# A change to a kernel

A Trainium2 kernel in raw Bass. Each change is traced through the code before it is run; then its result is given, and at the end why.

## The inputs

The reference program's inputs, by name, type and shape:

~~~text
x: float32 [64, 32, 512]
itok_B_0_7: int32 [64]
itok_B_2182_4065: int32 [64]
_lenS: int32 [64]
L0_cond_W_sess: float32 [8, 32, 64]
L0_cond_b_sess: float32 [8, 64]
L0_cond_W2: float32 [64, 32]
L0_cond_b2: float32 [32]
L0_ffn_A: float32 [4, 16, 512]
L0_ffn_B: float32 [4, 512, 16]
L0_ffn_Wr: float32 [4, 512]
L1_cond_W: float32 [512, 512]
L1_cond_Wr: float32 [8, 512]
L1_cond_A: float32 [8, 16, 512]
L1_cond_B: float32 [8, 512, 16]
L1_ffn_W_base: float32 [512, 512]
L1_ffn_b_base: float32 [512]
L1_ffn_enc0: float32 [32, 512]
L1_ffn_enc1: float32 [8, 512]
L1_ffn_coefs0: float32 [3, 512, 32]
L1_ffn_coefs1: float32 [3, 512, 8]
L1_ffn_mask0: bool [3, 512, 32]
L1_ffn_mask1: bool [3, 512, 8]
~~~

## The kernel

This version passes the check below. Parts that the changes do not touch are left out, as marked.

~~~python
from contextlib import ExitStack
import numpy as np
import concourse.bass as bass
from concourse import mybir
class Tile:
    def __init__(self, n, c, ring, total):
        self.n, self.c, self.ring, self.total = n, c, ring, total
        self.slot = c % ring
    def __add__(self, d):
        return Tile(self.n, self.c + d, self.ring, self.total)
    def __sub__(self, d):
        return self + (-d)
# ... lines 13 to 15 left out
    def count(self, per_tile=1, more=0):
        if self.n is None:
            return per_tile * self.c + more
        return self.n * (per_tile * self.ring) + (per_tile * self.c + more)
    def round(self, per_round, more=0):
        if self.n is None:
            return per_round * (self.c // self.ring) + more
        return self.n * per_round + (per_round * (self.c // self.ring) + more)
    def after(self, d):
        return self.n is not None or self.c >= d
def run_tiles(eng, ring, total, first, last, body):
    head = 2 * ring - 1
    rounds = (total - 2 - head) // ring
    stop = head + rounds * ring
    for c in range(first, head):
        body(Tile(None, c, ring, total))
    with eng.Fori(0, rounds) as n:
        for c in range(head, head + ring):
            body(Tile(n, c, ring, total))
    for c in range(stop, last + 1):
        body(Tile(None, c, ring, total))
def adaln_ffn(nc, x, session_ids, seq_lens, channel_counts, W_sess, b_sess, W2, b2, A0, B0, Wr0,
              W, Wr1, A1, B1, W_base, b_base, enc0, enc1, coefs0, coefs1, mask0, mask1, dft, out):
    fp32, f32r = mybir.dt.float32, mybir.dt.float32r
    i32, u8 = mybir.dt.int32, mybir.dt.uint8
    ALU = mybir.AluOpType
    ACT = mybir.ActivationFunctionType
    X = mybir.AxisListType.X
    ds = bass.ds
    NB, C, T = x.shape
    S, _, H = W_sess.shape
    P = 128
    QB = P // C
    NT = NB // QB
    NC = T // P
    E0, R = A0.shape[0], A0.shape[1]
    E1 = A1.shape[0]
    D = T
    K0, K1 = E0 * R, E1 * R
    NM = K0 + E0
    R0, R1 = enc0.shape[0], enc1.shape[0]
    RE = R0 + R1
    NE = coefs0.shape[0]
    L1C = K1 + E1
    NX = L1C + D
    HX = NX // 2
    OA = HX - L1C
    LANG_BIAS, SCALE0, SCALE1, NEG = 5.0, 4.0, 2.0, -3.0e38
# ... lines 64 to 66 left out
    with ctx:
        def sb(name, shape, dt=fp32):
            return ctx.enter_context(nc.sbuf_tensor(name, shape, dt))
        def sem(name):
            return ctx.enter_context(nc.semaphore(name))
        bank = [ctx.enter_context(nc.psum_tensor(f"bank{k}", [P, 512], fp32)) for k in range(8)]
        ident = sb("ident", [P, P])
        delta = sb("delta", [P, C])
# ... lines 75 to 81 left out
        rev1 = sb("rev1", [P, E1])
        lane1 = sb("lane1", [P, E1])
        id_b = sb("id_b", [P, NB], i32)
        cc_b = sb("cc_b", [P, NB], i32)
        sl_b = sb("sl_b", [P, NB], i32)
        id_tok = sb("id_tok", [P, NT])
# ... lines 88 to 100 stand in the diff
        routers = sb("routers", [NM + E1, D])
        routersT = sb("routersT", [P, NC, NM + E1])
        w_nat = sb("w_nat", [P, NC, D])
# ... lines 104 to 117 stand in the diff
        mxh = sb("mxh", [P, NC, NX], f32r)
        mxl = sb("mxl", [P, NC, NX], f32r)
        bmh = sb("bmh", [P, NX], f32r)
        bml = sb("bml", [P, NX], f32r)
# ... lines 122 to 124 left out
        xn = sb("xn", [P, 2, T])
        xh = [sb(f"xh{k}", [P, T], f32r) for k in range(2)]
        xl = [sb(f"xl{k}", [P, T], f32r) for k in range(2)]
        wbh = [sb(f"wbh{k}", [P, QB, H], f32r) for k in range(2)]
        wbl = [sb(f"wbl{k}", [P, QB, H], f32r) for k in range(2)]
        hact = sb("hact", [P, 2, 2, T])
        ysum = sb("ysum", [P, 2, NC, QB, C])
        y0 = sb("y0", [P, 2, NC, QB, C])
        mid = sb("mid", [P, NT, NM])
        r0 = [sb(f"r0_{k}", [P, NT, E0]) for k in range(7)]
        s0 = [sb(f"s0_{k}", [P, NT]) for k in range(8)]
        gates0 = sb("gates0", [P, NT, E0])
# ... lines 137 to 140 left out
        gm = sb("gm", [P, 3, 2, K0])
        gmt = [sb(f"gmt{k}", [P, P], f32r) for k in range(3)]
# ... lines 143 to 145 left out
        r1 = [sb(f"r1_{k}", [P, E1]) for k in range(8)]
        s1 = [sb(f"s1_{k}", [P, 1]) for k in range(9)]
        o_sb = sb("o_sb", [P, 3, D])
        lens_in, sess_in, bsess_in, w2_in, b2_in = map(sem, ("lens_in", "sess_in", "bsess_in", "w2_in", "b2_in"))
        routers_in, coef_in, dft_in, enc_in = map(sem, ("routers_in", "coef_in", "dft_in", "enc_in"))
# ... lines 151 to 158 stand in the diff
        xh_ready, xl_ready, wb_ready = sem("xh_ready"), sem("xl_ready"), sem("wb_ready")
        a_done, h_ready = sem("a_done"), sem("h_ready")
        y_done, ysum_ready, y0_ready = sem("y_done"), sem("ysum_ready"), sem("y0_ready")
        mid_done, mid_saved = sem("mid_done"), sem("mid_saved")
        g_done, g_saved, wb_done, wb_saved = sem("g_done"), sem("g_saved"), sem("wb_done"), sem("wb_saved")
        a1t_done, a1t_saved, m1_done, m1_saved = sem("a1t_done"), sem("a1t_saved"), sem("m1_done"), sem("m1_saved")
        mx_ready, mxh_ready, mxl_ready, wr1_saved = sem("mx_ready"), sem("mxh_ready"), sem("mxl_ready"), sem("wr1_saved")
        m2_done, m2h_ready, m2l_ready = sem("m2_done"), sem("m2h_ready"), sem("m2l_ready")
        bm_done, bmh_ready, bml_ready = sem("bm_done"), sem("bmh_ready"), sem("bml_ready")
        route0, gap0_ready, exp0_ready, gates0_ready = sem("route0"), sem("gap0_ready"), sem("exp0_ready"), sem("gates0_ready")
        x2_in = [sem(f"x2_in{k}") for k in range(3)]
        xt_done, xth_ready, xtl_ready = sem("xt_done"), sem("xth_ready"), sem("xtl_ready")
        gm_ready, gmt_done, gmth_ready, gmtl_ready = sem("gm_ready"), sem("gmt_done"), sem("gmth_ready"), sem("gmtl_ready")
        l1_done, route1, gap1_ready, exp1_ready = sem("l1_done"), sem("route1"), sem("gap1_ready"), sem("exp1_ready")
        gh_ready, ght_done, ghth_ready, ghtl_ready = sem("gh_ready"), sem("ght_done"), sem("ghth_ready"), sem("ghtl_ready")
        out_done, out_saved, half_saved, gate1 = sem("out_done"), sem("out_saved"), sem("half_saved"), sem("gate1")
        stored = [sem(f"stored{k}") for k in range(3)]
# ... lines 176 to 181 stand in the diff
            sp.dma_start(id_b[:, :], session_ids.partition_broadcast(P)).then_inc(lens_in, 16)
            sp.dma_start(cc_b[:, :], channel_counts.partition_broadcast(P)).then_inc(lens_in, 16)
            sp.dma_start(sl_b[:, :], seq_lens.partition_broadcast(P)).then_inc(lens_in, 16)
            sp.dma_start(w_sess[:, :, :], W_sess.rearrange("(j s) c h -> (s c) j h", j=2)).then_inc(sess_in, 16)
            sp.dma_start(routers[0:K0, :], A0.rearrange("e r t -> (e r) t")).then_inc(routers_in, 16)
            sp.dma_start(routers[K0:NM, :], Wr0).then_inc(routers_in, 16)
            sp.dma_start(routers[NM:NM + E1, :], Wr1).then_inc(routers_in, 16)
            def load(t):
                if not t.real:
                    return
                if t.after(2):
                    sp.wait_ge(xl_ready, t.count(1, -1))
# ... lines 194 to 206 left out
            def step(t):
                load2(t + 2)
                store(t - 2)
# ... lines 210 to 213 left out
        def _(pool):
# ... lines 215 to 233 left out
            g.affine_select(out=quad[:, :], in_=quad[:, :], compare_op=ALU.is_ge, fill=0.0,
                            base=0, pattern=[[-C, QB]], channel_multiplier=1).then_inc(zeroed, 1)
            pool.wait_ge(zeroed, 4 + QB)
            g.affine_select(out=quad[:, :], in_=quad[:, :], compare_op=ALU.is_ge, fill=0.0,
                            base=C - 1, pattern=[[C, QB]], channel_multiplier=-1).then_inc(zeroed, 1)
            g.affine_select(out=ident[:, :], in_=ident[:, :], compare_op=ALU.not_equal, fill=1.0,
                            base=0, pattern=[[-1, P]], channel_multiplier=1).then_inc(ident_ready, 1)
            g.memset(w2_blk[:, :], 0.0).then_inc(zeroed, 1)
            g.memset(enc[:, :], 0.0).then_inc(zeroed, 1)
            g.memset(wsum[:, :, :], 0.0).then_inc(zeroed, 1)
            pool.wait_ge(zeroed, 8 + QB)
            pool.dma_start(w2_blk[0:H, 0:C], W2).then_inc(w2_in, 16)
# ... lines 246 to 270 stand in the diff
                pool.wait_ge(ysum_ready, t.count(1, 1))
                if t.after(2):
                    pool.wait_ge(mid_done, t.count(1, -1))
                g.tensor_tensor(y0[:, t.slot, :, :, :], ysum[:, t.slot, :, :, :],
# ... lines 275 to 316 stand in the diff
                    act.wait_ge(a_done, t.count(2, j + 1))
                    if t.after(2) and j == 0:
# ... lines 319 to 347 stand in the diff
                    if u.after(3):
# ... lines 349 to 364 stand in the diff
            v = nc.vector
            dve.wait_ge(consts, 5)
            v.tensor_scalar(quad_tmp[:, 0:1], p_col[:, :], float(C), None, ALU.is_ge).then_inc(prep, 1)
            dve.wait_ge(prep, 1)
            for q in range(2, QB):
                src, dst = (quad_tmp[:, q % 2:q % 2 + 1], quad_tmp[:, (q + 1) % 2:(q + 1) % 2 + 1])
                if q == QB - 1:
                    dst = quad_no[:, :]
                v.scalar_tensor_tensor(dst, p_col[:, :], float(C * q), src, ALU.is_ge, ALU.add).then_inc(prep, 1)
                dve.wait_ge(prep, q)
            v.scalar_tensor_tensor(in_quad[:, :], quad_no[:, :], -float(C), p_col[:, :], ALU.mult, ALU.add).then_inc(prep, 1)
            dve.wait_ge(lens_in, 48)
            for j in range(2):
                v.tensor_scalar(id_eq[:, j, :], id_b[:, :], -float(j * S // 2), quad_no[:, :], ALU.add,
                                ALU.is_equal).then_inc(prep, 1)
# ... lines 380 to 421 stand in the diff
                if u.real:
                    dve.wait_ge(xh_ready, u.count(1, 1))
                    v.tensor_tensor(xl[u.slot][:, :], xn[:, u.slot, :], xh[u.slot][:, :].bitcast(fp32),
                                    ALU.subtract).then_inc(xl_ready, 1)
                u = t - 1
                if u.real:
                    dve.wait_ge(y_done, u.count(1, 1))
                    if u.after(2):
                        dve.wait_ge(y0_ready, u.count(1, -1))
                    v.tensor_tensor(ysum[:, u.slot, :, :, :].rearrange("p k b c -> p (k b) c"),
                                    bank_y[u.slot][:, :].rearrange("p (n c) -> p n c", c=C),
                                    b2_b[:, :].unsqueeze(1).to_broadcast([P, NC * QB, C]), ALU.add).then_inc(ysum_ready, 1)
                u = t - 2
                if u.real:
                    dve.wait_ge(mid_done, u.count(1, 1))
                    v.tensor_copy(mid[:, ds(u.count(), 1), :].squeeze(1), bank_mid[:, 0:NM]).then_inc(mid_saved, 1)
            run_tiles(dve, 2, NT, -1, NT + 1, step)
            done = [0]
            def then(ins, s):
                done[0] += 1
                ins.then_inc(s, 1)
                dve.wait_ge(s, done[0])
# ... lines 444 to 447 left out
            def over(s):
                return s[:, :].unsqueeze(2).to_broadcast(wide)
            def first_max(values, top, eq, ranked, best, hot):
                then(v.tensor_reduce(top[:, :], values, X, ALU.max), route0)
                then(v.tensor_tensor(eq[:, :, :], values, over(top), ALU.is_equal), route0)
                then(v.tensor_tensor(ranked[:, :, :], eq[:, :, :], rev, ALU.mult), route0)
                then(v.tensor_reduce(best[:, :], ranked[:, :, :], X, ALU.max), route0)
                then(v.tensor_tensor(hot[:, :, :], ranked[:, :, :], over(best), ALU.is_equal), route0)
            first_max(logits, s0[0], r0[0], r0[1], s0[1], r0[2])
# ... lines 457 to 467 stand in the diff
            dve.wait_ge(a1t_saved, 1)
            dve.wait_ge(wr1_saved, 1)
            for d in range(NC):
                dve.wait_ge(m1_saved, d + 1)
                diag = mx[:, d, L1C + d * P:L1C + (d + 1) * P]
                v.tensor_tensor(diag, diag, ident[:, :], ALU.add).then_inc(mx_ready, 1)
            for d in range(NC):
                dve.wait_ge(mxh_ready, d + 1)
                v.tensor_tensor(mxl[:, d, :], mx[:, d, :], mxh[:, d, :].bitcast(fp32), ALU.subtract).then_inc(mxl_ready, 1)
            dve.wait_ge(m2h_ready, 1)
# ... lines 478 to 488 stand in the diff
                n = [0]
                def then1(ins):
# ... lines 491 to 497 stand in the diff
                then1(v.scalar_tensor_tensor(w, l, top, rev1[:, :], ALU.is_equal, ALU.mult))
                then1(v.tensor_reduce(best, w, X, ALU.max))
                then1(v.tensor_scalar(hot1, w, best, None, ALU.is_equal))
# ... lines 501 to 524 stand in the diff
                                bank_1[:, 0:K1].rearrange("p (e r) -> p e r", e=E1),
                                gate.unsqueeze(2).to_broadcast([P, E1, R]), ALU.mult).then_inc(gh_ready, 1)
            def step2(t):
                u = t - 1
                if u.real:
                    route(u)
                u = t + 1
                if u.real:
# ... lines 533 to 545 stand in the diff
                    if u.after(3):
                        dve.wait_ge(stored[u.slot], u.round(16))
# ... lines 548 to 575 stand in the diff
            mm(bank[7][:, 0:NB], b_sess2[:, :, :].rearrange("s a h -> s (a h)"), one_hot[:, :],
               start=True, stop=True).then_inc(hbias_done, 1)
            pe.wait_ge(routers_in, 48)
            pe.wait_ge(ident_ready, 1)
            n = NM + E1
# ... lines 581 to 621 stand in the diff
                last = mm(bank[5][:, :], wsum[:, k, :], dft_sb[:, k, :], start=(k == 0), stop=(k == NC - 1))
            last.then_inc(g_done, 1)
            pe.wait_ge(wbase_in, 16)
            pe.wait_ge(enc_in, 32)
            pe.wait_ge(g_saved, 1)
            for m in range(NC):
                if m >= 2:
                    pe.wait_ge(wb_saved, m - 1)
                mm(bank[6 + m % 2][:, :], enc[:, m * P:(m + 1) * P], g_t[:, :], start=True, stop=False)
                for k in range(NC):
                    last = mm(bank[6 + m % 2][:, k * P:(k + 1) * P], wbase_nat[:, k, m * P:(m + 1) * P], ident[:, :],
                              start=False, stop=(k == NC - 1))
                last.then_inc(wb_done, 1)
            pe.wait_ge(a1_in, 16)
# ... lines 636 to 641 stand in the diff
                for m in range(NC):
                    last = mm(bank[d][:, :], w_nat[:, m, d * P:(d + 1) * P], wb_t[:, m, :], start=(m == 0), stop=(m == NC - 1))
                last.then_inc(m1_done, 1)
            pe.wait_ge(b_scaled, 3)
            pe.wait_ge(mid_saved, NT)
            for m in range(NC):
                last = mm(bank[4][:, :], b1_scaled[:, m, :], wb_t[:, m, :], start=(m == 0), stop=(m == NC - 1))
            last.then_inc(m2_done, 1)
            pe.wait_ge(mx_ready, NC)
# ... lines 651 to 662 stand in the diff
                    pe.wait_ge(x2_in[u.slot], u.round(16, 16))
                    if u.after(1):
                        pe.wait_ge(xtl_ready, u.count())
# ... lines 666 to 671 stand in the diff
                    b_0, b_1 = slots[u.slot]
                    for lhs, rhs in ((ght_h, m2h), (ght_h, m2l), (ght_l, m2h)):
                        mm(b_0[:, L1C:HX], lhs[u.slot][:, :], rhs[:, 0:OA], start=False, stop=False, skip_group_check=True)
                        last = mm(b_1[:, 0:HX], lhs[u.slot][:, :], rhs[:, OA:D], start=False, stop=False, skip_group_check=True)
# ... lines 676 to 681 stand in the diff
                    for k in range(NC):
                        for part, (lhs, rhs) in enumerate(((xth, mxh), (xth, mxl), (xtl, mxh))):
                            for h in range(2):
                                mm(slots[u.slot][h][:, 0:HX], lhs[u.slot][:, k, :], rhs[:, k, h * HX:(h + 1) * HX],
                                   start=(k == 0 and part == 0), stop=False)
# ... lines 687 to 710 stand in the diff
        "L1_ffn_b_base", "L1_ffn_enc0", "L1_ffn_enc1", "L1_ffn_coefs0", "L1_ffn_coefs1", "L1_ffn_mask0", "L1_ffn_mask1"]
def half_irfft(n):
    t = np.arange(n)
# ... lines 714 to 734 left out
~~~

## The check

Each version is built for the chip and then run in the instruction-level simulator with its race detector on. The run must end, and the outputs must be finite and agree with the reference within bounds. A version can fail by a data race, a semaphore race, a deadlock, NaN or inf, wrong values, a read of memory that it has not written, or a refusal by the build. The simulator fills memory that was never written with NaN and refuses most reads of bytes that still belong to an earlier tile.

## Change 1, to the kernel above

~~~diff
--- before.py
+++ after.py
@@ -88,13 +88,12 @@
         t_mask = sb("t_mask", [P, NC, NB])
         id_eq = sb("id_eq", [P, 2, NB])
         id_sel = sb("id_sel", [P, 2, NB])
-        select = sb("select", [P, 2 * NB, C])
+        select = sb("select", [P, 2 * NB, C], f32r)
         one_hot = sb("one_hot", [S, NB])
         w_sess = sb("w_sess", [P, 2, H])
+        w_sess2 = sb("w_sess2", [P, 2, 2, H], f32r)
         b_sess2 = sb("b_sess2", [S, 2, H])
-        w_sel = sb("w_sel", [P, NT, H])
-        w_selh = sb("w_selh", [P, NT, H], f32r)
-        w_sell = sb("w_sell", [P, NT, H])
+        w_sel = sb("w_sel", [P, NT, 2, H])
         h_bias = sb("h_bias", [P, NB // 2])
         w2_blk = sb("w2_blk", [P, 2 * C])
         b2_b = sb("b2_b", [P, C])
@@ -104,14 +103,14 @@
         wbase_nat = sb("wbase_nat", [P, NC, D])
         dft_sb = sb("dft_sb", [P, NC, D])
         enc = sb("enc", [P, D])
-        coef = sb("coef", [P, NE, NC, RE])
-        mask = sb("mask", [P, NE, NC, RE], u8)
+        coef = sb("coef", [P, NE * NC, RE])
+        mask = sb("mask", [P, NE * NC, RE], u8)
         wsum = sb("wsum", [P, NC, P])
         g_t = sb("g_t", [P, D])
         wb_t = sb("wb_t", [P, NC, D])
         a1_nat = sb("a1_nat", [P, D])
-        b1_t = sb("b1_t", [P, NC, K1])
-        b0_t = sb("b0_t", [P, NC, K0])
+        b1_t = sb("b1_t", [P, E1 * NC, R])
+        b0_t = sb("b0_t", [P, E0 * NC, R])
         b0_dup = sb("b0_dup", [P, NC, 2, K0])
         b1_scaled = sb("b1_scaled", [P, NC, K1])
         mx = sb("mx", [P, NC, NX])
@@ -151,8 +150,9 @@
         wbase_in, w_in, a1_in, b1_in, b0_in, bias_in = map(sem, ("wbase_in", "w_in", "a1_in", "b1_in", "b0_in", "bias_in"))
         zeroed, consts, ident_ready = sem("zeroed"), sem("consts"), sem("ident_ready")
         prep, select_ready, bias_hot = sem("prep"), sem("select_ready"), sem("bias_hot")
+        id_sel_ready = sem("id_sel_ready")
         wsel_done, hbias_done, routers_done = sem("wsel_done"), sem("hbias_done"), sem("routers_done")
-        wsel_saved, wsel_split, hbias_saved = sem("wsel_saved"), sem("wsel_split"), sem("hbias_saved")
+        wsess_split, wsel_saved, hbias_saved = sem("wsess_split"), sem("wsel_saved"), sem("hbias_saved")
         routersT_saved, wsum_ready, b_scaled = sem("routersT_saved"), sem("wsum_ready"), sem("b_scaled")
         wsum_step = sem("wsum_step")
         x1_in = [sem(f"x1_in{k}") for k in range(2)]
@@ -176,6 +176,13 @@
         bank_a, bank_y, bank_mid = bank[0:2], bank[2:4], bank[4]
         slots = [(bank[0], bank[1]), (bank[2], bank[3]), (bank[4], bank[5])]
         bank_g, bank_x = bank[6], bank[7]
+        bank_bm = bank[5], bank[3]
+        def select_part(engine, k):
+            n = NB // 2
+            return engine.tensor_tensor(
+                select[:, k * n:(k + 1) * n, :],
+                id_sel[:, :, :].rearrange("p j b -> p (j b)")[:, k * n:(k + 1) * n].unsqueeze(2).to_broadcast([P, n, C]),
+                delta[:, :].unsqueeze(1).to_broadcast([P, n, C]), ALU.mult)
         block = ctx.enter_context(nc.Block())
         @block.sync
         def _(sp):
@@ -246,25 +253,25 @@
             pool.dma_start(w2_blk[H:2 * H, C:2 * C], W2).then_inc(w2_in, 16)
             pool.dma_start(enc[0:R0, :], enc0).then_inc(enc_in, 16)
             pool.dma_start(enc[R0:RE, :], enc1).then_inc(enc_in, 16)
-            pool.wait_ge(b0_in, 16 * NC)
+            pool.wait_ge(id_sel_ready, 2)
+            select_part(g, 2).then_inc(select_ready, 1)
+            select_part(g, 3).then_inc(select_ready, 1)
+            pool.wait_ge(b0_in, 16)
             for k in range(2):
-                g.tensor_scalar(b0_dup[:, :, k, :], b0_t[:, :, :], SCALE0, None, ALU.mult).then_inc(b_scaled, 1)
-            pool.wait_ge(b1_in, 16 * NC)
-            g.tensor_scalar(b1_scaled[:, :, :], b1_t[:, :, :], SCALE1, None, ALU.mult).then_inc(b_scaled, 1)
-            def split_x(t):
+                g.tensor_scalar(b0_dup[:, :, k, :].rearrange("p k (e r) -> p k e r", e=E0),
+                                b0_t[:, :, :].rearrange("p (e k) r -> p k e r", e=E0), SCALE0, None, ALU.mult).then_inc(b_scaled, 1)
+            def spread_w(t):
                 if not t.real:
                     return
                 if t.after(2):
                     pool.wait_ge(a_done, t.count(2, -2))
-                pool.wait_ge(x1_in[t.slot], t.round(16, 16))
                 if t.n is None and t.c == 0:
-                    pool.wait_ge(wsel_split, 4)
+                    pool.wait_ge(wsel_saved, 4)
                 shape = [P, QB, H]
                 on = quad[:, :].unsqueeze(2).to_broadcast(shape)
-                for dst, src in ((wbh[t.slot], w_selh[:, :, :].bitcast(fp32)), (wbl[t.slot], w_sell[:, :, :])):
-                    g.tensor_tensor(dst[:, :, :], src[:, ds(t.count(), 1), :].to_broadcast(shape), on,
+                for part, dst in enumerate((wbh, wbl)):
+                    g.tensor_tensor(dst[t.slot][:, :, :], w_sel[:, ds(t.count(), 1), part, :].to_broadcast(shape), on,
                                     ALU.mult).then_inc(wb_ready, 1)
-                g.tensor_copy(xh[t.slot][:, :], xn[:, t.slot, :]).then_inc(xh_ready, 1)
             def mask_y(t):
                 if not t.real:
                     return
@@ -275,42 +282,59 @@
                                 t_mask[:, :, ds(t.count(QB), QB)].unsqueeze(3).to_broadcast([P, NC, QB, C]),
                                 ALU.mult).then_inc(y0_ready, 1)
             def step(t):
-                split_x(t + 1)
+                spread_w(t + 1)
                 mask_y(t - 1)
             run_tiles(pool, 2, NT, -1, NT + 1, step)
-            for d in range(NC):
-                pool.wait_ge(mx_ready, d + 1)
-                g.tensor_copy(mxh[:, d, :], mx[:, d, :]).then_inc(mxh_ready, 1)
+            def gate_l0(t):
+                if not t.real:
+                    return
+                if t.after(3):
+                    pool.wait_ge(gmt_done, t.count(1, -2))
+                shape = [P, 2, E0, R]
+                g.tensor_tensor(gm[:, t.slot, :, :].rearrange("p a (e r) -> p a e r", e=E0),
+                                mid[:, ds(t.count(), 1), 0:K0].rearrange("p a (e r) -> p a e r", e=E0).to_broadcast(shape),
+                                gates0[:, ds(t.count(), 1), :].unsqueeze(3).to_broadcast(shape),
+                                ALU.mult).then_inc(gm_ready, 1)
+            pool.wait_ge(gates0_ready, 1)
+            run_tiles(pool, 3, NT, -2, NT + 1, lambda t: gate_l0(t + 2))
         @block.scalar
         def _(act):
             a = nc.scalar
             act.dma_start(b_sess2[:, 0, :], b_sess).then_inc(bsess_in, 16)
             act.dma_start(b_sess2[:, 1, :], b_sess).then_inc(bsess_in, 16)
             act.dma_start(b2_b[:, :], b2.partition_broadcast(P)).then_inc(b2_in, 16)
-            for e in range(NE):
-                act.dma_start(coef[:, e, :, 0:R0], coefs0[e].rearrange("(k p) r -> p k r", p=P)).then_inc(coef_in, 16)
-                act.dma_start(coef[:, e, :, R0:RE], coefs1[e].rearrange("(k p) r -> p k r", p=P)).then_inc(coef_in, 16)
-                act.dma_start(mask[:, e, :, 0:R0], mask0[e].rearrange("(k p) r -> p k r", p=P)).then_inc(coef_in, 16)
-                act.dma_start(mask[:, e, :, R0:RE], mask1[e].rearrange("(k p) r -> p k r", p=P)).then_inc(coef_in, 16)
-            for k in range(NC):
-                act.dma_start(b0_t[:, k, :].rearrange("p (e r) -> p e r", e=E0),
-                              B0[:, k * P:(k + 1) * P, :].rearrange("e p r -> p e r")).then_inc(b0_in, 16)
-                act.dma_start(b1_t[:, k, :].rearrange("p (e r) -> p e r", e=E1),
-                              B1[:, k * P:(k + 1) * P, :].rearrange("e p r -> p e r")).then_inc(b1_in, 16)
+            for dst, src in ((coef, (coefs0, coefs1)), (mask, (mask0, mask1))):
+                act.dma_start(dst[:, :, 0:R0], src[0].rearrange("e (k p) r -> p (e k) r", p=P)).then_inc(coef_in, 16)
+                act.dma_start(dst[:, :, R0:RE], src[1].rearrange("e (k p) r -> p (e k) r", p=P)).then_inc(coef_in, 16)
             act.dma_start(dft_sb[:, :, :], dft.rearrange("(k p) n -> p k n", p=P)).then_inc(dft_in, 16)
             act.dma_start(wbase_nat[:, :, :], W_base.rearrange("(k p) n -> p k n", p=P)).then_inc(wbase_in, 16)
             act.dma_start(w_nat[:, :, :], W.rearrange("(k p) n -> p k n", p=P)).then_inc(w_in, 16)
+            act.dma_start(b0_t[:, :, :], B0.rearrange("e (k p) r -> p (e k) r", p=P)).then_inc(b0_in, 16)
+            act.dma_start(b1_t[:, :, :], B1.rearrange("e (k p) r -> p (e k) r", p=P)).then_inc(b1_in, 16)
             act.dma_start(a1_nat[:, :], A1.rearrange("e r d -> (e r) d")).then_inc(a1_in, 16)
             act.dma_start(bias_b[:, :], b_base.partition_broadcast(P)).then_inc(bias_in, 16)
-            for k in range(2):
+            for k in range(4):
                 act.wait_ge(wsel_done, k + 1)
-                a.activation(w_sel[:, k * 8:(k + 1) * 8, :], bank[5 + k][:, :], ACT.Copy).then_inc(wsel_saved, 1)
+                a.activation(w_sel[:, k * 4:(k + 1) * 4, :, :].rearrange("p g a h -> p (g a h)"), bank[k][:, :],
+                             ACT.Copy).then_inc(wsel_saved, 1)
             act.wait_ge(hbias_done, 1)
             for k in range(2):
                 a.activation(h_bias[k * H:(k + 1) * H, :], bank[7][k * H:(k + 1) * H, k:NB:2],
                              ACT.Copy).then_inc(hbias_saved, 1)
             act.wait_ge(hbias_saved, 2)
+            act.wait_ge(g_done, 1)
+            a.activation(g_t[:, :], bank[5][:, :], ACT.Copy).then_inc(g_saved, 1)
+            for m in range(NC):
+                act.wait_ge(wb_done, m + 1)
+                a.activation(wb_t[:, m, :], bank[6 + m % 2][:, :], ACT.Copy).then_inc(wb_saved, 1)
+            act.wait_ge(a1t_done, 1)
+            a.activation(mx[:, :, 0:K1], bank[5][:, :].rearrange("p (k n) -> p k n", k=NC), ACT.Copy).then_inc(a1t_saved, 1)
+            def split_x(t):
+                act.wait_ge(x1_in[t.slot], t.round(16, 16))
+                a.activation(xh[t.slot][:, :], xn[:, t.slot, :], ACT.Copy).then_inc(xh_ready, 1)
             def gelu(t):
+                if (t + 2).real and not t.real:
+                    split_x(t + 2)
                 if not t.real:
                     return
                 for j in range(2):
@@ -319,29 +343,28 @@
                         act.wait_ge(y_done, t.count(1, -1))
                     a.activation(hact[:, t.slot, j, :], bank_a[j][:, :], ACT.Gelu,
                                  bias=h_bias[:, ds(t.count(2, j), 1)]).then_inc(h_ready, 1)
-            run_tiles(act, 2, NT, 0, NT - 1, gelu)
-            act.wait_ge(g_done, 1)
-            a.activation(g_t[:, :], bank[5][:, :], ACT.Copy).then_inc(g_saved, 1)
+                if (t + 2).real:
+                    split_x(t + 2)
+            run_tiles(act, 2, NT, -2, NT - 1, gelu)
             act.wait_ge(gap0_ready, 1)
-            a.activation(s0[5][:, :], s0[4][:, :], ACT.Exp).then_inc(exp0_ready, 1)
-            for m in range(NC):
-                act.wait_ge(wb_done, m + 1)
-                a.activation(wb_t[:, m, :], bank[6 + m % 2][:, :], ACT.Copy).then_inc(wb_saved, 1)
-            act.wait_ge(a1t_done, 1)
-            a.activation(mx[:, :, 0:K1], bank[5][:, :].rearrange("p (k n) -> p k n", k=NC), ACT.Copy).then_inc(a1t_saved, 1)
+            a.activation(s0[5][:, :], s0[4][:, :], ACT.Sigmoid, scale=-1.0).then_inc(exp0_ready, 1)
+            a.activation(s0[6][:, :], s0[4][:, :], ACT.Sigmoid).then_inc(exp0_ready, 1)
             for d in range(NC):
                 act.wait_ge(m1_done, d + 1)
                 a.activation(mx[:, d, L1C:NX], bank[d][:, :], ACT.Copy).then_inc(m1_saved, 1)
+                act.wait_ge(mx_ready, d + 1)
+                a.activation(mxh[:, d, :], mx[:, d, :], ACT.Copy).then_inc(mxh_ready, 1)
             act.wait_ge(m2_done, 1)
             a.activation(m2h[:, :], bank[4][:, :], ACT.Copy).then_inc(m2h_ready, 1)
             for k in range(2):
                 act.wait_ge(bm_done, k + 1)
-                a.activation(bmh[:, k * HX:(k + 1) * HX], bank[5 + k][:, 0:HX], ACT.Copy).then_inc(bmh_ready, 1)
+                a.activation(bmh[:, k * HX:(k + 1) * HX], bank_bm[k][:, 0:HX], ACT.Copy).then_inc(bmh_ready, 1)
             def step(t):
                 u = t - 1
                 if u.real:
                     act.wait_ge(gap1_ready, u.count(1, 1))
-                    a.activation(s1[3][:, :], s1[2][:, :], ACT.Exp).then_inc(exp1_ready, 1)
+                    a.activation(s1[5][:, :], s1[2][:, :], ACT.Sigmoid, scale=-1.0).then_inc(exp1_ready, 1)
+                    a.activation(s1[6][:, :], s1[2][:, :], ACT.Sigmoid).then_inc(exp1_ready, 1)
                 u = t + 1
                 if u.real:
                     act.wait_ge(xt_done, u.count(1, 1))
@@ -349,16 +372,16 @@
                         act.wait_ge(l1_done, u.count(1, -2))
                     a.activation(xth[u.slot][:, :, :], bank_x[:, :].rearrange("p (k n) -> p k n", k=NC),
                                  ACT.Copy).then_inc(xth_ready, 1)
+                u = t + 1
+                if u.real:
+                    act.wait_ge(gmt_done, u.count(1, 1))
+                    a.activation(gmt[u.slot][:, :], bank_g[:, P:2 * P], ACT.Copy).then_inc(gmth_ready, 1)
                 u = t - 1
                 if u.real:
                     act.wait_ge(ght_done, u.count(1, 1))
                     if u.after(3):
                         act.wait_ge(out_done, u.count(1, -2))
                     a.activation(ght_h[u.slot][:, :], bank_g[:, 0:P], ACT.Copy).then_inc(ghth_ready, 1)
-                u = t + 1
-                if u.real:
-                    act.wait_ge(gmt_done, u.count(1, 1))
-                    a.activation(gmt[u.slot][:, :], bank_g[:, P:2 * P], ACT.Copy).then_inc(gmth_ready, 1)
             run_tiles(act, 3, NT, -1, NT + 1, step)
         @block.vector
         def _(dve):
@@ -380,42 +403,39 @@
             dve.wait_ge(prep, QB + 2)
             for j in range(2):
                 v.scalar_tensor_tensor(id_sel[:, j, :], cc_b[:, :], in_quad[:, :], id_eq[:, j, :], ALU.is_gt,
-                                       ALU.mult).then_inc(prep, 1)
-            dve.wait_ge(prep, QB + 4)
+                                       ALU.mult).then_inc(id_sel_ready, 1)
+            dve.wait_ge(sess_in, 16)
+            v.tensor_copy(w_sess2[:, :, 0, :], w_sess[:, :, :]).then_inc(wsess_split, 1)
+            dve.wait_ge(id_sel_ready, 2)
             dve.wait_ge(zeroed, 5 + QB)
-            for k in range(4):
-                n = NB // 2
-                v.tensor_tensor(select[:, k * n:(k + 1) * n, :],
-                                id_sel[:, :, :].rearrange("p j b -> p (j b)")[:, k * n:(k + 1) * n].unsqueeze(2).to_broadcast([P, n, C]),
-                                delta[:, :].unsqueeze(1).to_broadcast([P, n, C]), ALU.mult).then_inc(select_ready, 1)
+            select_part(v, 0).then_inc(select_ready, 1)
+            dve.wait_ge(wsess_split, 1)
+            v.tensor_tensor(w_sess2[:, :, 1, :], w_sess[:, :, :], w_sess2[:, :, 0, :].bitcast(fp32),
+                            ALU.subtract).then_inc(wsess_split, 1)
+            select_part(v, 1).then_inc(select_ready, 1)
             v.tensor_scalar(one_hot[:, :], id_b[0:S, :], p_col[0:S, :], None, ALU.is_equal).then_inc(bias_hot, 1)
             for k in range(NC):
                 v.tensor_scalar(t_mask[:, k, :], sl_b[:, :], t_col[:, k:k + 1], None, ALU.is_gt).then_inc(prep, 1)
-            dve.wait_ge(coef_in, 64 * NE)
-            v.tensor_tensor(coef[:, :, :, :].rearrange("p e k r -> p (e k r)"), coef[:, :, :, :].rearrange("p e k r -> p (e k r)"),
-                            mask[:, :, :, :].rearrange("p e k r -> p (e k r)"), ALU.mult).then_inc(wsum_step, 1)
+            dve.wait_ge(coef_in, 64)
+            v.tensor_tensor(coef[:, :, :], coef[:, :, :], mask[:, :, :], ALU.mult).then_inc(wsum_step, 1)
             dve.wait_ge(wsum_step, 1)
             dve.wait_ge(zeroed, 8 + QB)
-            v.tensor_tensor(wsum[:, :, 0:RE], coef[:, 0, :, :], coef[:, 1, :, :], ALU.add).then_inc(wsum_step, 1)
+            v.tensor_tensor(wsum[:, :, 0:RE], coef[:, 0:NC, :], coef[:, NC:2 * NC, :], ALU.add).then_inc(wsum_step, 1)
             for e in range(2, NE):
                 dve.wait_ge(wsum_step, e)
-                v.tensor_tensor(wsum[:, :, 0:RE], wsum[:, :, 0:RE], coef[:, e, :, :], ALU.add).then_inc(wsum_step, 1)
-            for k in range(2):
-                dve.wait_ge(wsel_saved, k + 1)
-                v.tensor_copy(w_selh[:, k * 8:(k + 1) * 8, :], w_sel[:, k * 8:(k + 1) * 8, :]).then_inc(wsel_split, 1)
-            dve.wait_ge(wsel_split, 2)
-            for k in range(2):
-                v.tensor_tensor(w_sell[:, k * 8:(k + 1) * 8, :], w_sel[:, k * 8:(k + 1) * 8, :],
-                                w_selh[:, k * 8:(k + 1) * 8, :].bitcast(fp32), ALU.subtract).then_inc(wsel_split, 1)
+                v.tensor_tensor(wsum[:, :, 0:RE], wsum[:, :, 0:RE], coef[:, e * NC:(e + 1) * NC, :], ALU.add).then_inc(wsum_step, 1)
             dve.wait_ge(routers_done, 1)
             v.tensor_copy(routersT[:, :, :], bank_mid[:, 0:NC * (NM + E1)].rearrange("p (k n) -> p k n", k=NC)).then_inc(routersT_saved, 1)
+            dve.wait_ge(b1_in, 16)
+            v.tensor_scalar(b1_scaled[:, :, :].rearrange("p k (e r) -> p k e r", e=E1),
+                            b1_t[:, :, :].rearrange("p (e k) r -> p k e r", e=E1), SCALE1, None, ALU.mult).then_inc(b_scaled, 1)
             for q in range(QB):
                 v.tensor_copy(id_tok[q * C:(q + 1) * C, :], id_b[q * C:(q + 1) * C, q:NB:QB]).then_inc(prep, 1)
-            dve.wait_ge(prep, 2 * QB + 4 + NC)
+            dve.wait_ge(prep, 2 * QB + 2 + NC)
             dve.wait_ge(b2_in, 16)
             v.tensor_tensor(lang[:, :, :], id_tok[:, :].unsqueeze(2).to_broadcast([P, NT, E1]),
                             lane1[:, :].unsqueeze(1).to_broadcast([P, NT, E1]), ALU.is_equal).then_inc(prep, 1)
-            dve.wait_ge(prep, 2 * QB + 4 + NC + 1)
+            dve.wait_ge(prep, 2 * QB + 3 + NC)
             v.tensor_scalar(lang[:, :, :], lang[:, :, :], LANG_BIAS, None, ALU.mult).then_inc(prep, 1)
             def step(t):
                 u = t + 1
@@ -457,11 +477,8 @@
             then(v.scalar_tensor_tensor(r0[3][:, :, :], r0[2][:, :, :], NEG, logits, ALU.mult, ALU.add), route0)
             first_max(r0[3][:, :, :], s0[2], r0[0], r0[1], s0[3], r0[4])
             v.tensor_tensor(s0[4][:, :], s0[2][:, :], s0[0][:, :], ALU.subtract).then_inc(gap0_ready, 1)
-            dve.wait_ge(exp0_ready, 1)
-            then(v.tensor_scalar(s0[6][:, :], s0[5][:, :], 1.0, None, ALU.add), route0)
-            then(v.reciprocal(s0[7][:, :], s0[6][:, :]), route0)
-            then(v.tensor_tensor(s0[6][:, :], s0[5][:, :], s0[7][:, :], ALU.mult), route0)
-            then(v.tensor_tensor(r0[5][:, :, :], r0[2][:, :, :], over(s0[7]), ALU.mult), route0)
+            dve.wait_ge(exp0_ready, 2)
+            then(v.tensor_tensor(r0[5][:, :, :], r0[2][:, :, :], over(s0[5]), ALU.mult), route0)
             then(v.tensor_tensor(r0[6][:, :, :], r0[4][:, :, :], over(s0[6]), ALU.mult), route0)
             v.tensor_tensor(gates0[:, :, :], r0[5][:, :, :], r0[6][:, :, :], ALU.add).then_inc(gates0_ready, 1)
             v.tensor_copy(mx[:, :, K1:L1C], routersT[:, :, NM:NM + E1]).then_inc(wr1_saved, 1)
@@ -478,11 +495,10 @@
             v.tensor_tensor(m2l[:, :], bank[4][:, :], m2h[:, :].bitcast(fp32), ALU.subtract).then_inc(m2l_ready, 1)
             for k in range(2):
                 dve.wait_ge(bmh_ready, k + 1)
-                v.tensor_tensor(bml[:, k * HX:(k + 1) * HX], bank[5 + k][:, 0:HX],
+                v.tensor_tensor(bml[:, k * HX:(k + 1) * HX], bank_bm[k][:, 0:HX],
                                 bmh[:, k * HX:(k + 1) * HX].bitcast(fp32), ALU.subtract).then_inc(bml_ready, 1)
-            dve.wait_ge(gates0_ready, 1)
             dve.wait_ge(bias_in, 16)
-            ROUTE1 = 11
+            ROUTE1 = 12
             def route(t):
                 dve.wait_ge(l1_done, t.count(1, 1))
                 bank_1 = slots[t.slot][0]
@@ -491,7 +507,7 @@
                     n[0] += 1
                     ins.then_inc(route1, 1)
                     dve.wait_ge(route1, t.count(ROUTE1, n[0]))
-                l, w, hot1, l2, w2_, hot2, gate = (r1[k][:, :] for k in range(7))
+                l, w, hot1, l2, w2_, hot2, gate, hot2g = (r1[k][:, :] for k in range(8))
                 top, best, gap, ex, den, g1, g2, top2, best2 = (s1[k][:, :] for k in range(9))
                 then1(v.tensor_tensor(l, bank_1[:, K1:L1C], lang[:, ds(t.count(), 1), :].squeeze(1), ALU.add))
                 then1(v.tensor_reduce(top, l, X, ALU.max))
@@ -501,24 +517,13 @@
                 then1(v.scalar_tensor_tensor(l2, hot1, NEG, l, ALU.mult, ALU.add))
                 then1(v.tensor_reduce(top2, l2, X, ALU.max))
                 v.tensor_tensor(gap, top2, top, ALU.subtract).then_inc(gap1_ready, 1)
-                v.scalar_tensor_tensor(w2_, l2, top2, rev1[:, :], ALU.is_equal, ALU.mult).then_inc(route1, 1)
-                dve.wait_ge(exp1_ready, t.count(1, 1))
-                v.tensor_scalar(den, ex, 1.0, None, ALU.add).then_inc(route1, 1)
-                n[0] += 2
-                dve.wait_ge(route1, t.count(ROUTE1, n[0]))
-                v.tensor_reduce(best2, w2_, X, ALU.max).then_inc(route1, 1)
-                v.reciprocal(g1, den).then_inc(route1, 1)
-                n[0] += 2
+                then1(v.scalar_tensor_tensor(w2_, l2, top2, rev1[:, :], ALU.is_equal, ALU.mult))
+                then1(v.tensor_reduce(best2, w2_, X, ALU.max))
+                then1(v.tensor_scalar(hot2, w2_, best2, None, ALU.is_equal))
+                dve.wait_ge(exp1_ready, t.count(2, 2))
+                then1(v.tensor_scalar(hot2g, hot2, g2, None, ALU.mult))
+                then1(v.scalar_tensor_tensor(gate, hot1, g1, hot2g, ALU.mult, ALU.add))
                 assert n[0] == ROUTE1
-                dve.wait_ge(route1, t.count(ROUTE1, n[0]))
-                m = [0]
-                def then2(ins):
-                    m[0] += 1
-                    ins.then_inc(gate1, 1)
-                    dve.wait_ge(gate1, t.count(3, m[0]))
-                then2(v.tensor_tensor(g2, ex, g1, ALU.mult))
-                then2(v.tensor_scalar(hot2, w2_, best2, g2, ALU.is_equal, ALU.mult))
-                then2(v.scalar_tensor_tensor(gate, hot1, g1, hot2, ALU.mult, ALU.add))
                 if t.after(3):
                     dve.wait_ge(ght_done, t.count(1, -2))
                 v.tensor_tensor(gh[:, t.slot, :].rearrange("p (e r) -> p e r", e=E1),
@@ -533,13 +538,6 @@
                     dve.wait_ge(xth_ready, u.count(1, 1))
                     v.tensor_tensor(xtl[u.slot][:, :, :], bank_x[:, :].rearrange("p (k n) -> p k n", k=NC),
                                     xth[u.slot][:, :, :].bitcast(fp32), ALU.subtract).then_inc(xtl_ready, 1)
-                    if u.after(3):
-                        dve.wait_ge(gmt_done, u.count(1, -2))
-                    shape = [P, 2, E0, R]
-                    v.tensor_tensor(gm[:, u.slot, :, :].rearrange("p a (e r) -> p a e r", e=E0),
-                                    mid[:, ds(u.count(), 1), 0:K0].rearrange("p a (e r) -> p a e r", e=E0).to_broadcast(shape),
-                                    gates0[:, ds(u.count(), 1), :].unsqueeze(3).to_broadcast(shape),
-                                    ALU.mult).then_inc(gm_ready, 1)
                 u = t - 2
                 if u.real:
                     dve.wait_ge(out_done, u.count(1, 1))
@@ -548,28 +546,28 @@
                     b_0, b_1 = slots[u.slot]
                     v.tensor_tensor(o_sb[:, u.slot, 0:OA], b_0[:, L1C:HX], bias_b[:, 0:OA], ALU.add).then_inc(half_saved, 1)
                     v.tensor_tensor(o_sb[:, u.slot, OA:D], b_1[:, 0:HX], bias_b[:, OA:D], ALU.add).then_inc(out_saved, 1)
+                u = t + 1
+                if u.real:
+                    dve.wait_ge(gmth_ready, u.count(1, 1))
+                    v.tensor_tensor(gmt[u.slot][K0:2 * K0, :], bank_g[K0:2 * K0, P:2 * P],
+                                    gmt[u.slot][K0:2 * K0, :].bitcast(fp32), ALU.subtract).then_inc(gmtl_ready, 1)
                 u = t - 1
                 if u.real:
                     dve.wait_ge(ghth_ready, u.count(1, 1))
                     v.tensor_tensor(ght_l[u.slot][:, :], bank_g[:, 0:P], ght_h[u.slot][:, :].bitcast(fp32),
                                     ALU.subtract).then_inc(ghtl_ready, 1)
-                u = t + 1
-                if u.real:
-                    dve.wait_ge(gmth_ready, u.count(1, 1))
-                    v.tensor_tensor(gmt[u.slot][K0:2 * K0, :], bank_g[K0:2 * K0, P:2 * P],
-                                    gmt[u.slot][K0:2 * K0, :].bitcast(fp32), ALU.subtract).then_inc(gmtl_ready, 1)
             run_tiles(dve, 3, NT, -1, NT + 1, step2)
         @block.tensor
         def _(pe):
             mm = nc.tensor.matmul
-            pe.wait_ge(sess_in, 16)
+            pe.wait_ge(wsess_split, 2)
             pe.wait_ge(select_ready, 4)
             for t in range(NT):
                 for j in range(2):
-                    last = mm(bank[5 + t // 8][:, (t % 8) * H:(t % 8 + 1) * H],
+                    last = mm(bank[t // 4][:, (t % 4) * 2 * H:(t % 4 + 1) * 2 * H],
                               select[:, j * NB + t * QB:j * NB + (t + 1) * QB, :].rearrange("p b c -> p (b c)"),
-                              w_sess[:, j, :], start=(j == 0), stop=(j == 1))
-                if t % 8 == 7:
+                              w_sess2[:, j, :, :].rearrange("p a h -> p (a h)"), start=(j == 0), stop=(j == 1))
+                if t % 4 == 3:
                     last.then_inc(wsel_done, 1)
             pe.wait_ge(bsess_in, 32)
             pe.wait_ge(bias_hot, 1)
@@ -581,41 +579,6 @@
             for k in range(NC):
                 last = nc.tensor.transpose(bank_mid[:, k * n:(k + 1) * n], routers[:, k * P:(k + 1) * P], ident[0:n, 0:n])
             last.then_inc(routers_done, 1)
-            pe.wait_ge(w2_in, 32)
-            pe.wait_ge(routersT_saved, 1)
-            def step(t):
-                u = t
-                if u.real:
-                    pe.wait_ge(xl_ready, u.count(1, 1))
-                    pe.wait_ge(wb_ready, u.count(2, 2))
-                    for j in range(2):
-                        wh = wbh[u.slot][:, 2 * j:2 * j + 2, :].rearrange("p b h -> p (b h)")
-                        wl = wbl[u.slot][:, 2 * j:2 * j + 2, :].rearrange("p b h -> p (b h)")
-                        if u.after(1):
-                            pe.wait_ge(h_ready, u.count(2, j - 1))
-                        mm(bank_a[j][:, :], wh, xh[u.slot][:, :], start=True, stop=False)
-                        mm(bank_a[j][:, :], wh, xl[u.slot][:, :], start=False, stop=False)
-                        mm(bank_a[j][:, :], wl, xh[u.slot][:, :], start=False, stop=True).then_inc(a_done, 1)
-                u = t - 1
-                if u.real:
-                    if u.after(2):
-                        pe.wait_ge(ysum_ready, u.count(1, -1))
-                    for j in range(2):
-                        pe.wait_ge(h_ready, u.count(2, j + 1))
-                        for k in range(NC):
-                            last = mm(bank_y[u.slot][:, k * P + j * 2 * C:k * P + (j + 1) * 2 * C],
-                                      hact[:, u.slot, j, k * P:(k + 1) * P], w2_blk[:, :], start=True, stop=True)
-                    last.then_inc(y_done, 1)
-                u = t - 2
-                if u.real:
-                    pe.wait_ge(y0_ready, u.count(1, 1))
-                    if u.after(1):
-                        pe.wait_ge(mid_saved, u.count())
-                    for k in range(NC):
-                        last = mm(bank_mid[:, 0:NM], y0[:, u.slot, k, :, :].rearrange("p b c -> p (b c)"),
-                                  routersT[:, k, 0:NM], start=(k == 0), stop=(k == NC - 1))
-                    last.then_inc(mid_done, 1)
-            run_tiles(pe, 2, NT, 0, NT + 1, step)
             pe.wait_ge(dft_in, 16)
             pe.wait_ge(wsum_step, NE)
             for k in range(NC):
@@ -636,6 +599,42 @@
             for k in range(NC):
                 last = nc.tensor.transpose(bank[5][:, k * P:(k + 1) * P], a1_nat[:, k * P:(k + 1) * P], ident[:, :])
             last.then_inc(a1t_done, 1)
+            pe.wait_ge(w2_in, 32)
+            pe.wait_ge(routersT_saved, 1)
+            pe.wait_ge(wsel_saved, 4)
+            def step(t):
+                u = t
+                if u.real:
+                    pe.wait_ge(xl_ready, u.count(1, 1))
+                    pe.wait_ge(wb_ready, u.count(2, 2))
+                    for j in range(2):
+                        wh = wbh[u.slot][:, 2 * j:2 * j + 2, :].rearrange("p b h -> p (b h)")
+                        wl = wbl[u.slot][:, 2 * j:2 * j + 2, :].rearrange("p b h -> p (b h)")
+                        if u.after(1):
+                            pe.wait_ge(h_ready, u.count(2, j - 1))
+                        mm(bank_a[j][:, :], wh, xh[u.slot][:, :], start=True, stop=False)
+                        mm(bank_a[j][:, :], wh, xl[u.slot][:, :], start=False, stop=False)
+                        mm(bank_a[j][:, :], wl, xh[u.slot][:, :], start=False, stop=True).then_inc(a_done, 1)
+                u = t - 1
+                if u.real:
+                    if u.after(2):
+                        pe.wait_ge(ysum_ready, u.count(1, -1))
+                    for j in range(2):
+                        pe.wait_ge(h_ready, u.count(2, j + 1))
+                        for k in range(NC):
+                            last = mm(bank_y[u.slot][:, k * P + j * 2 * C:k * P + (j + 1) * 2 * C],
+                                      hact[:, u.slot, j, k * P:(k + 1) * P], w2_blk[:, :], start=True, stop=True)
+                    last.then_inc(y_done, 1)
+                u = t - 2
+                if u.real:
+                    pe.wait_ge(y0_ready, u.count(1, 1))
+                    if u.after(1):
+                        pe.wait_ge(mid_saved, u.count())
+                    for k in range(NC):
+                        last = mm(bank_mid[:, 0:NM], y0[:, u.slot, k, :, :].rearrange("p b c -> p (b c)"),
+                                  routersT[:, k, 0:NM], start=(k == 0), stop=(k == NC - 1))
+                    last.then_inc(mid_done, 1)
+            run_tiles(pe, 2, NT, 0, NT + 1, step)
             pe.wait_ge(w_in, 16)
             pe.wait_ge(wb_saved, NC)
             for d in range(NC):
@@ -651,12 +650,9 @@
             pe.wait_ge(a1t_saved, 1)
             for h in range(2):
                 for d in range(NC):
-                    last = mm(bank[5 + h][:, 0:HX], b0_dup[:, d, :, :].rearrange("p a n -> p (a n)"),
+                    last = mm(bank_bm[h][:, 0:HX], b0_dup[:, d, :, :].rearrange("p a n -> p (a n)"),
                               mx[:, d, h * HX:(h + 1) * HX], start=(d == 0), stop=(d == NC - 1))
                 last.then_inc(bm_done, 1)
-            pe.wait_ge(bml_ready, 2)
-            pe.wait_ge(m2l_ready, 1)
-            pe.wait_ge(mxl_ready, NC)
             def step2(t):
                 u = t + 1
                 if u.real:
@@ -666,6 +662,15 @@
                     for k in range(NC):
                         last = nc.tensor.transpose(bank_x[:, k * P:(k + 1) * P], xs[:, u.slot, k * P:(k + 1) * P], ident[:, :])
                     last.then_inc(xt_done, 1)
+                u = t + 1
+                if u.real:
+                    pe.wait_ge(gm_ready, u.count(1, 1))
+                    if u.after(3):
+                        pe.wait_ge(ghtl_ready, u.count(1, -2))
+                    elif u.after(1):
+                        pe.wait_ge(gmtl_ready, u.count())
+                    nc.tensor.transpose(bank_g[:, P:2 * P], gm[:, u.slot, :, :].rearrange("p a n -> p (a n)"),
+                                        ident[:, :]).then_inc(gmt_done, 1)
                 u = t - 2
                 if u.real:
                     pe.wait_ge(ghtl_ready, u.count(1, 1))
@@ -676,6 +681,8 @@
                     last.then_inc(out_done, 1)
                 u = t
                 if u.real:
+                    if u.n is None and u.c == 0:
+                        pe.wait_ge(mxl_ready, NC)
                     pe.wait_ge(xtl_ready, u.count(1, 1))
                     if u.after(3):
                         pe.wait_ge(out_saved, u.count(1, -2))
@@ -687,24 +694,20 @@
                 u = t - 1
                 if u.real:
                     pe.wait_ge(gh_ready, u.count(1, 1))
-                    if (u + 1).real:
-                        pe.wait_ge(gmtl_ready, u.count(1, 2))
+                    if (u + 2).real:
+                        pe.wait_ge(gmtl_ready, u.count(1, 3))
                     nc.tensor.transpose(bank_g[:, 0:P], gh[:, u.slot, :], ident[:, :]).then_inc(ght_done, 1)
                 u = t
                 if u.real:
                     pe.wait_ge(gmtl_ready, u.count(1, 1))
+                    if u.n is None and u.c == 0:
+                        pe.wait_ge(bml_ready, 2)
+                        pe.wait_ge(m2l_ready, 1)
                     for rhs in (bmh, bml):
                         for h in range(2):
                             last = mm(slots[u.slot][h][:, 0:HX], gmt[u.slot][:, :], rhs[:, h * HX:(h + 1) * HX],
                                       start=False, stop=(rhs is bml))
                     last.then_inc(l1_done, 1)
-                u = t + 1
-                if u.real:
-                    pe.wait_ge(gm_ready, u.count(1, 1))
-                    if u.after(2):
-                        pe.wait_ge(ghtl_ready, u.count(1, -1))
-                    nc.tensor.transpose(bank_g[:, P:2 * P], gm[:, u.slot, :, :].rearrange("p a n -> p (a n)"),
-                                        ident[:, :]).then_inc(gmt_done, 1)
             run_tiles(pe, 3, NT, -1, NT + 1, step2)
 _INS = ["x", "itok_B_0_7", "itok_B_2182_4065", "_lenS", "L0_cond_W_sess", "L0_cond_b_sess", "L0_cond_W2", "L0_cond_b2",
         "L0_ffn_A", "L0_ffn_B", "L0_ffn_Wr", "L1_cond_W", "L1_cond_Wr", "L1_cond_A", "L1_cond_B", "L1_ffn_W_base",
~~~

### Trace

1. The hunks in order.
   - Buffers: `select` becomes f32r, `w_sess2` is new, `w_sel` gains a part axis, `w_selh`/`w_sell` go, and `coef`, `mask`, `b0_t`, `b1_t` are reshaped.
   - Semaphores: `id_sel_ready` is new and `wsess_split` replaces `wsel_split`.
   - Helpers: `bank_bm` is banks 5 and 3, and `select_part` is added.
   - Pool: builds select parts 2 and 3, spreads w, loses `split_x`, the `b1_scaled` scaling and `mxh`, and gains `gate_l0`.
   - ACT: merged DMAs, four w_sel copies, g/wb/a1t copies moved before gelu, `split_x`, sigmoids, `mxh`, and gmth before ghth.
   - DVE: w split, `prep` counts, `b1_scaled`, shorter gates, `ROUTE1 = 12`, and gmtl before ghtl.
   - PE: wsel in banks 0–3, g/wb/a1t before the x loop, bm in banks 5/3, the gm transpose moved earlier, and waits moved to tile 0.

2. Sizes. `w2_blk[H:2 * H` and 512-wide banks fit H=64, T=512, NC=4. The slice `2 * j:2 * j + 2` over two j fits QB=4, so C=32. Four banks of four tiles give NT=16 and NB=64.

3. W selection. DVE writes `w_sess2[:, :, 0, :]` after `sess_in`, waits `wsess_split` 1, then writes part 1, and PE waits for 2. Parts 0 and 1 of `select` come from DVE and parts 2 and 3 from Pool; 4 parts × 32 = 128 = 2·NB rows. Can `select_ready` 4 be met early? There are exactly four increments, so no. Pool reads `id_sel` after `id_sel_ready` 2, and `delta` after its own `zeroed` wait of 8+QB. All operands are in SBUF, so they are legal for Pool.

4. Bank t//4 receives columns (t%4)·128 to +128, ending at 512. `start=True` clears only written bits, by the Trainium skill's PSUM page, and the earlier tile's group is finished. ACT copies 4·2·64 = 512 columns. Select is 0/1, so part 0 carries the rounded w and part 1 the remainder, which are the values the spread needs. Pool waits `wsel_saved` 4 before tile 0.

5. `prep` was shortened by two. It counts 1 + (QB−2) + 1 = QB, then two id_eq make QB+2, NC masks, and QB id_tok give 2QB+2+NC. The lang op makes 2QB+3+NC. Both printed waits match. Lines 444–447 are left out, so a wait there cannot be checked.

6. Merged DMAs. In "e (k p) r -> p (e k) r", stride e equals NC times stride k, so the merge is legal. Four coef/mask DMAs give `coef_in` 64; b0 and b1 give 16 each. The slices `coef[:, e * NC:(e + 1) * NC, :]` keep the e-major order. `wsum_step` reaches 1+1+(NE−2) = NE, which PE waits for. The `(e k) r -> k e r` views of b0 and b1 give the old (e r) layout. `b_scaled` has two Pool increments and one DVE increment, and the wait is for all 3.

7. Early g/wb/a1t. Does wb m=1 overwrite `h_bias`'s bank 7? PE waits `g_saved`, and ACT issues that copy after `act.wait_ge(hbias_saved, 2)`. Bank 5 is reused for a1t after `g_saved`. PE, ACT and DVE take these stages in a compatible order: DVE makes wsum before it waits on xh, and `routers_done` was signalled by PE before g. No cycle forms.

8. x loop. `gelu(-2)` splits tile 0, `gelu(-1)` tile 1, and `gelu(0)` tile 2 after `a_done` 2. With ring 2, head=3, rounds=5, stop=13: the loop's last tile is 12, which splits 14; the tail at 13 splits 15, and 14 and 15 split nothing. The write of xh for t+2 follows `a_done` 2t+2, the last matmul reading that slot. xl inherits that order through `xh_ready`. `load(t+2)` waits `xl_ready` t+1, so tile t's xn was read. PE's A(t) waits for gelu(t−1), which is reached after split(t), so there is no deadlock.

9. Bank reuse at entry. `bank_a` and `bank_y` hold w_sel sums, so `pe.wait_ge(wsel_saved, 4)` is needed, and it is there. At exit m1 writes banks 0–3 without its own guard. Is gelu(15) or the last ysum still reading? PE waited `h_ready` 32 for Y(15) and `y0_ready` 16, which follows `ysum_ready` 16. Both readers are finished.

10. `mx`. ACT copies block d, DVE adds ident after `m1_saved`, and ACT waits `mx_ready` d+1 before mxh. DVE waited `a1t_saved` and `wr1_saved` first, so every column of the mxh read is ordered. bm writes bank 3 after `mx_ready` 4, hence after ACT read m1's d=3, and bank 5 after `a1t_saved`.

11. Delayed waits. At t=0 PE writes banks 0/1 for tile 0, already read by ACT, and waits `mxl_ready`. Tile 1 writes banks 2/3 at t=1 and tile 2 writes 4/5 at t=2. Both follow the t=0 waits `bml_ready` 2 and `m2l_ready` 1, so bm's banks and bank 4 are free. m2h/m2l are first read at t=2.

12. `gate_l0`, ring 3: head=5, rounds=3, stop=14. The prefix gives tiles 0–6, the loop 7–15, and the tail nothing real. Slot reuse waits `gmt_done` t−2, meaning tile t−3 is transposed. `gates0_ready` also orders `mid`, which DVE had consumed to make the gates.

13. Bank 6 is the sharp point: can PE write it while ACT or DVE reads?
   - The gm transpose for u=1, 2 waits `gmtl_ready` u.
   - For u≥3 it waits `ghtl_ready` u−2, so ght tile u−3 is read. That ght was itself issued after `gmtl_ready` covered tile u−1.
   - ght(t−1) waits `gmtl_ready` t+2 values, covering gm tile t+1.
   - At t=15, `(u + 2).real` is false. Then OUT(13) waits ghtl 13, and step 14 already waited gmtl 15.
   - At t=16 OUT(14) waits ghtl 14.
   
   DVE's subtraction follows ACT's copy each time, so no two engines meet there.

14. Deadlock in the new step order. At step t, PE issues gm(t+1) and OUT(t−2) before waiting for gh(t−1). ACT goes sigmoid, xth, gmth, ghth; DVE goes route, xtl, out, gmtl, ghtl. PE's wait for gmtl(t+1) needs only `l1_done` of t−1 and `out_done` of t−2, both earlier. ghth needs ght, which comes after. The gmt overwrite follows ACT's `l1_done` wait in xth.

15. Gates. gap = top2 − top, so sigmoid(−gap) is 1/(1+e^gap), the first gate, and sigmoid(gap) is the second. s0[5], s0[6] and s1[5]=g1, s1[6]=g2 match. `exp0_ready` 2 and `exp1_ready` count(2,2) cover both. The `then1` calls are 7 before gap and 5 after, 12 = `ROUTE1`. r1 has 8 entries for the 8 names. ACT's next g1/g2 write waits gap(t+1), issued after `gate` was waited for.

16. Space shrinks: w_sel data falls from 12 KiB to 8 KiB and `w_sess2` adds 1 KiB.

17. No fault was found. The riskiest new access is the gm transpose into bank 6 between ght tiles. It is closed by `pe.wait_ge(ghtl_ready, u.count(1, -2))` with `pe.wait_ge(gmtl_ready, u.count(1, 3))`. The forecast is a pass; the remaining doubt lies in the lines left out.

Verdict before the run: it passes the check (chance of passing: 86 in 100).

### Result

The version passed the check.

## Why change 1 passed

A near version failed with a data race:

~~~text
PsumBankConflict: PSUM bank conflict (core 0): PE WRITE(bank6) and the earlier Activation READ(bank6) both use PSUM bank 6, partitions 0-31, and nothing orders them: the earlier instruction is Activation instruction #89 and engine PE is only synchronized with Activation instructions through #88.
Prior Instruction I-580 : ACT Activation wait:S[gmt_done]>=1 out=[dt.float32r@gmt0_set:[[128, 128], [1, 128]]] in=[dt.float32@bank6_set+128:[[512, 128], [1, 128]], 0, 1, 0] func=ActivationFunctionType.Copy  update:S[gmth_ready]++1
[cut]
~~~

From that version to this one:

~~~diff
--- before.py
+++ after.py
@@ -668,4 +668,6 @@
                     if u.after(3):
                         pe.wait_ge(ghtl_ready, u.count(1, -2))
+                    elif u.after(1):
+                        pe.wait_ge(gmtl_ready, u.count())
                     nc.tensor.transpose(bank_g[:, P:2 * P], gm[:, u.slot, :, :].rearrange("p a n -> p (a n)"),
                                         ident[:, :]).then_inc(gmt_done, 1)
@@ -693,6 +695,6 @@
                 if u.real:
                     pe.wait_ge(gh_ready, u.count(1, 1))
-                    if (u + 1).real:
-                        pe.wait_ge(gmtl_ready, u.count(1, 2))
+                    if (u + 2).real:
+                        pe.wait_ge(gmtl_ready, u.count(1, 3))
                     nc.tensor.transpose(bank_g[:, 0:P], gh[:, u.slot, :], ident[:, :]).then_inc(ght_done, 1)
                 u = t
~~~

The riskiest move is the gm transpose into `bank_g[:, P:2 * P]`. It used to stand at the end of `step2`, after the wait for the current tile's `gmtl_ready`; now it precedes both that wait and the ght transpose.

In the near version nothing in this block waited for bank 6's readers at u=1 and u=2. At t=0 PE waits `xtl_ready` 1, which covers ACT's xth copy of tile 0 but not the gmt copy ACT issues next. The message fits: ACT #89 is the `gmt0` copy reading bank 6, and PE is synchronized only through #88. The PE write is not identified; likely it is gm(1). `elif u.after(1)` with `pe.wait_ge(gmtl_ready, u.count())` closes this, since DVE's gmtl follows `gmth_ready`.

The second edit matches the move: in step t the newest gm tile is t+1, which is u+2 for u=t-1, so ght must wait `u.count(1, 3)`. With the old `u.count(1, 2)`, ght(0) would not wait for gmt 2; that alone was not run. From u=3, `ghtl_ready` u-2 implies ght(u-3), issued after `gmtl_ready` u.

The deciding rule comes from the Trainium skill's PSUM page and the message: two engines may not touch one bank and quadrant unordered, even in different columns.

On a chip. No chip run of this version is shown, and a pass in the simulator leaves that open.

The trace in hindsight. The forecast was right, and step 13 decided it: it found the waits for u=1, 2, for u≥3 and for ght. Of these the near version lacked the first and counted the last one short; the `ghtl_ready` wait for u≥3 it already had. One wording is false. Step 14 says gmtl(t+1) "needs only `l1_done` of t−1 and `out_done` of t−2"; DVE reaches it also through `xth_ready` and `gmth_ready`, so it needs `xt_done` and `gmt_done` of tile t+1 too. Both are issued earlier in the same PE step, so no cycle follows. Step 9 is too strong in calling `pe.wait_ge(wsel_saved, 4)` needed: PE's earlier `g_saved` wait, on an ACT copy issued after the four w_sel copies, and its `wb_ready` wait, which follows Pool's `wsel_saved` 4, already give that order. Step 2 inferred shapes; step 5 left lines 444–447 open, and step 3's order for `delta` rests on left-out lines. For the simulator the pass settles these doubts. The recounts of 12 route increments, the tile ranges and the buffer sizes hold.

To carry over. When a PE write into a PSUM bank shared by column halves is moved earlier, recheck its wait against the other engines' last reads of either half, including the first tiles that an `after(n)` guard skips, and shift the waits of the bank's other writer by the same tile.
